# A change to a kernel

A Trainium2 kernel in raw Bass for eight cores. Each change is traced through the code before it is run; then its result is given, and at the end why.

## The inputs

From the reference program:

~~~python
kernel_name = 'mk_seq_preln_d1_jaxref_1024_ed2715'
def setup_inputs(seed: int = 0):
    np.random.seed(seed)
    _w = jnp.asarray
    def _L0_attn_setup():
        import jax, jax.numpy as jnp
        import numpy as np
        B, S, E, H = (2, 2048, 1024, 16)
        D = E // H
        key = jax.random.key(seed)
        ks = jax.random.split(key, 8)
        hidden_states = jax.random.normal(ks[0], (B, S, E), dtype=jnp.float32)
        Wq = jax.random.normal(ks[1], (E, E), dtype=jnp.float32) * 0.02
        Wk = jax.random.normal(ks[2], (E, E), dtype=jnp.float32) * 0.02
        Wv = jax.random.normal(ks[3], (E, E), dtype=jnp.float32) * 0.02
        bq = jnp.zeros((E,), jnp.float32)
        bk = jnp.zeros((E,), jnp.float32)
        bv = jnp.zeros((E,), jnp.float32)
        eye = jnp.eye(E, dtype=jnp.float32)
        Wfq = eye + jax.random.normal(ks[4], (E, E), dtype=jnp.float32) * 0.02
        Wfk = eye + jax.random.normal(ks[5], (E, E), dtype=jnp.float32) * 0.02
        bfq = jnp.zeros((E,), jnp.float32)
        bfk = jnp.zeros((E,), jnp.float32)
        return dict(hidden_states=hidden_states, Wq=Wq, bq=bq, Wk=Wk, bk=bk, Wv=Wv, bv=bv, Wfq=Wfq, bfq=bfq, Wfk=Wfk, bfk=bfk)
    _L0_attn_in = _L0_attn_setup()
    def _L0_ffn_setup():
        import jax, jax.numpy as jnp
        import numpy as np
        HIDDEN = 1024
        INNER = 4096
        def _weight_quant(w):
            scale = 1.0 / jnp.clip(jnp.mean(jnp.abs(w)), 1e-05)
            wq = jnp.clip(jnp.round(w * scale), -1.0, 1.0) / scale
            return w + jax.lax.stop_gradient(wq - w)
        def _act_quant(x):
            scale = 127.0 / jnp.clip(jnp.max(jnp.abs(x), axis=-1, keepdims=True), 1e-05)
            xq = jnp.clip(jnp.round(x * scale), -128.0, 127.0) / scale
            return x + jax.lax.stop_gradient(xq - x)
        def _bitlinear(x, w):
            return jnp.einsum('bsi,oi->bso', _act_quant(x), _weight_quant(w))
        key = jax.random.key(seed)
        k0, k1, k2, k3 = jax.random.split(key, 4)
        x = jax.random.normal(k0, (4, 2048, HIDDEN), dtype=jnp.float32)
        w_gate = jax.random.normal(k1, (INNER, HIDDEN), dtype=jnp.float32) / np.sqrt(HIDDEN)
        w_up = jax.random.normal(k2, (INNER, HIDDEN), dtype=jnp.float32) / np.sqrt(HIDDEN)
        w_down = jax.random.normal(k3, (HIDDEN, INNER), dtype=jnp.float32) / np.sqrt(INNER)
        return {'x': x, 'w_gate': w_gate, 'w_up': w_up, 'w_down': w_down}
    _L0_ffn_in = _L0_ffn_setup()
    _d = {
        "L0_attn_hidden_states": _L0_attn_in["hidden_states"],
        "L0_attn_Wq": _L0_attn_in["Wq"],
        "L0_attn_bq": _L0_attn_in["bq"],
        "L0_attn_Wk": _L0_attn_in["Wk"],
        "L0_attn_bk": _L0_attn_in["bk"],
        "L0_attn_Wv": _L0_attn_in["Wv"],
        "L0_attn_bv": _L0_attn_in["bv"],
        "L0_attn_Wfq": _L0_attn_in["Wfq"],
        "L0_attn_bfq": _L0_attn_in["bfq"],
        "L0_attn_Wfk": _L0_attn_in["Wfk"],
        "L0_attn_bfk": _L0_attn_in["bfk"],
        "L0_ffn_w_gate": _L0_ffn_in["w_gate"],
        "L0_ffn_w_up": _L0_ffn_in["w_up"],
        "L0_ffn_w_down": _L0_ffn_in["w_down"],
    }
    _x0 = _d["L0_attn_hidden_states"]
    _d["L0_attn_hidden_states"] = jax.random.normal(jax.random.fold_in(jax.random.key(seed), 1), (4, 4096, 1024), dtype=_x0.dtype)
    del _x0
    return _d
~~~

## The kernel

This version passes the check below. Parts that the changes do not touch are left out, as marked.

~~~python
import numpy as np
import ml_dtypes
import concourse.bass as bass
import concourse.mybir as mybir
from concourse.bass_utils import run_bass_kernel_spmd
from contextlib import ExitStack
F32 = mybir.dt.float32
F16 = mybir.dt.float16
BF16 = mybir.dt.bfloat16
I32 = mybir.dt.int32
F8 = mybir.dt.float8e4
AX = mybir.AxisListType.X
ALU = mybir.AluOpType
ACTF = mybir.ActivationFunctionType
bfd = ml_dtypes.bfloat16
D = 1024
CH = D // 128
DI = 4096
# ... lines 19 to 21 left out
TQ = 16
TKV = 32
NQ = TQ * 128
ROUND32 = 12582912.0
ROUND16 = 1536.0
DEFER = 5
NWST = 4
NWF = 3
LAG = 3
NXF = 6
class Token:
    def __init__(self, name):
        self.name = name
        self.sem = None
        self.val = None
class Program:
    COUNT = {"tensor": "cPE", "vector": "cDV", "scalar": "cAC",
# ... lines 39 to 44 left out
    def at(self, *name):
        if name not in self.tokens:
            self.tokens[name] = Token(name)
        return self.tokens[name]
    def put(self, eng, fn, after=(), done=None, sem=None):
        by = 16 if sem else 1
        sem = sem or (self.COUNT[eng] if done else None)
        if sem:
            self.count[sem] = self.count.get(sem, 0) + by
        if done:
            tok = self.at(*done)
            assert tok.val is None, done
            tok.sem, tok.val = sem, self.count[sem]
        self.lists[eng].append((fn, tuple(a for a in after if a), sem, by))
    def run(self, eng, e, sems):
        seen = {}
        for fn, after, sem, by in self.lists[eng]:
            need = {}
            for tok in after:
                assert tok.val is not None, tok.name
                if tok.val > seen.get(tok.sem, 0):
                    need[tok.sem] = max(need.get(tok.sem, 0), tok.val)
            seen.update(need)
            need = list(need.items())
# ... lines 69 to 71 left out
            if need:
                inst.wait_op(sems[need[-1][0]], need[-1][1], "sem-ge")
            if sem:
                inst.then_inc(sems[sem], by)
def build_nc():
    nc = bass.Bass("TRN2", target_bir_lowering=False,
                   dynamic_dma_scratch_size=1024)
    P = Program()
    at = P.at
    def ext(name, shape, dt=F32):
        return nc.dram_tensor(name, shape, dt, kind="ExternalInput")
    x_own, x_oth = ext("x_own", [NQ, D]), ext("x_oth", [NQ, D])
    w_in = {n: ext(n, [D, D]) for n in ("wk", "wfkT", "wvT", "wq", "wfqT")}
    bk8, bq8 = ext("bk8", [128, CH]), ext("bq8", [128, CH])
    b_in = {n: ext(n, [D]) for n in ("bfk", "bfq", "bv")}
    wg_in, wu_in = ext("wgT", [D, DI]), ext("wuT", [D, DI])
# ... lines 88 to 94 stand in the diff
        assert top[0] <= 229344, top[0]
        return top[0] - size
    def sb(name, n, dt, off):
        return nc.alloc_sbuf_tensor_at(name, [128, n], dt, offset=off)
    rSM = region(4096)
    rWG, rWU, rWC = region(32768), region(32768), region(32768)
    rWV, rXR, rLG = region(16384), region(16384), region(8192)
    rXT, rXH, rVS = region(16384), region(6144), region(4160)
    rBB, rKV, rTM = region(8192), region(2112), region(4096)
    rBV, rEL, rWS = region(4096), region(2048), region(8192 * NWST)
    rHQ = region(4096)
    identb = sb("identb", 128, BF16, rSM)
    identh = sb("identh", 128, F16, rSM + 256)
    ones = sb("ones", 128, F32, rSM + 512)
    b8 = sb("b8", 2 * CH, F32, rSM + 1024)
    cst = sb("cst", 8, F32, rSM + 1088)
    absc = sb("absc", 48, F32, rSM + 1152)
    msum = sb("msum", 16, F32, rSM + 1344)
# ... lines 113 to 119 stand in the diff
    rden = sb("rden", 16, F32, rSM + 1792)
    bn2 = sb("bn2", 12, F32, rSM + 1856)
    mv2 = sb("mv2", 2, F32, rSM + 1920)
    l2 = sb("l2", 16, F32, rSM + 1952)
    hmx = sb("hmx", 8, F32, rSM + 2016)
    hsc = sb("hsc", 32, F32, rSM + 2176)
    nw = sb("nw", 2, F32, rSM + 2112)
    lnv = sb("lnv", 4, F32, rSM + 2144)
    wnat = sb("wnat", CH * D, BF16, rWG)
    wfT = sb("wfT", CH * D, BF16, rWG + 16384)
    wg8 = sb("wg8", CH * DI, F8, rWG)
    stage = sb("stage", 8 * D, F32, rWU)
    wu8 = sb("wu8", CH * DI, F8, rWU)
    wcq = sb("wcq", CH * D, BF16, rWC)
    wck = sb("wck", CH * D, BF16, rWC + 16384)
    wd8 = sb("wd8", 32 * D, F8, rWC)
    wv = sb("wv", CH * D, BF16, rWV)
# ... lines 137 to 146 stand in the diff
    hqTb = sb("hqTb", DI, BF16, rBB)
    hqTc = sb("hqTc", 2 * D, BF16, rXT + 12288)
    hqTd = sb("hqTd", 2 * D, BF16, rHQ)
# ... lines 150 to 154 left out
    eld = [sb("eld0", D, BF16, rEL), sb("eld1", D, BF16, rVS)]
    bkc = sb("bkc", D, F32, rBB)
    bqc = sb("bqc", D, F32, rBB + 4096)
# ... lines 158 to 162 left out
    def hqT_at(t, c):
        if t % 3 < 2:
            b = (hqTa, hqTb)[t % 3]
        else:
            b, c = (hqTc, hqTd)[c // 16], c % 16
        return b, c * 128
# ... lines 169 to 175 left out
    ps = st.enter_context(nc.psum_tensor("ps", [128, 4096], F32))
# ... lines 177 to 179 left out
    T = ps[:, 2048:2560]
    Tb, Th = T.bitcast(BF16), T.bitcast(F16)
    KB = [ps[:, 2560:3072], ps[:, 3072:3584], ps[:, 3584:4096]]
    def pe(fn, after=(), done=None):
        P.put("tensor", fn, after, done)
    def dv(fn, after=(), done=None):
        P.put("vector", fn, after, done)
    def ac(fn, after=(), done=None):
        P.put("scalar", fn, after, done)
    def gp(fn, after=(), done=None):
# ... lines 190 to 195 stand in the diff
    chunks += [("wfkT", j, 512, 512, wfT) for j in range(CH)]
    chunks += [("wvT", j, 0, D, wv) for j in range(CH)]
# ... lines 198 to 203 left out
    def load_chunk(n):
        name, j, o, k, _ = chunks[n]
        sp(f"dS{n % 8}", stage[:, (n % 8) * D:(n % 8) * D + k],
# ... lines 207 to 210 left out
    def cast_chunk(n, engs="va"):
# ... lines 212 to 216 left out
        after = [at("chunk", n)]
        if n >= NV:
            after.append(at("BK"))
        if on_dve(n):
            dv(lambda e: e.tensor_copy(o_, i_), after, ("cast", n))
        else:
            ac(lambda e: e.activation(o_, i_, ACTF.Copy, bias=0.0, scale=1.0),
               after, ("cast", n))
# ... lines 225 to 233 left out
    units = [(1, w, u) for w in range(2) for u in range(16)]
# ... lines 235 to 237 left out
    units += own
    NA = len(units)
    units += [(1, 2, u) for u in range(8, 16)] + [(2, 2, u) for u in range(16)]
    unit_id = {k: n for n, k in enumerate(units)}
    wslot_of = [n % NWST if n < NA else (n - NA) % NWF
                for n in range(len(units))]
    before = {}
    for n, s in enumerate(wslot_of):
        earlier = [m for m in range(n) if wslot_of[m] == s]
        before[n] = at("unit", earlier[-1]) if earlier else None
    last_x = max(m for m in range(len(units)) if wslot_of[m] == NWST - 1)
# ... lines 249 to 251 left out
    def unit_load(n):
        ps_, w, u = units[n]
        dst = wslot(n)
        if w == 2:
            dst = dst.rearrange("p (c i) -> p c i", i=D)
        sp(f"dW{wslot_of[n]}", dst, unit_src(w, u), [before[n]], ("wld", n))
    def unit_gp(n):
        ps_, w, u = units[n]
        if ps_ == 2:
            b = wslot(n)
            gp(lambda e: e.tensor_scalar(
                b, b, msum[:, 4 + w:5 + w], ROUND32, op0=ALU.mult,
                op1=ALU.add), [at("wld", n), at("scale", w)], ("usc", n))
    def unit_ac(n):
        ps_, w, u = units[n]
        b = wslot(n)
        if ps_ == 1:
            k = 16 * w + u
            ac(lambda e: e.activation(
                b, b, ACTF.Abs, bias=0.0, scale=1.0,
                accum_out=absc[:, k:k + 1]), [at("wld", n)], ("unit", n))
        else:
            o = unit_dst(w, u)
            after = [at("usc", n)]
            if w == 0 and u == 0:
                after += [at("CQ", 8)]
            if w == 1 and u == 0:
                after += [at("cast", len(chunks) - 1),
                          at("cast", len(chunks) - 2)]
            if w == 2 and u == 0:
                after += [at("Q", TQ - 1)]
            ac(lambda e: e.activation(
                o, b, ACTF.Sign, bias=cst[:, 1:2], scale=1.0,
                saturate=False), after, ("unit", n))
    def mean_dv1(w):
        dv(lambda e: e.reduce_sum(msum[:, w:w + 1],
                                  absc[:, 16 * w:16 * w + 16], axis=AX),
           [at("unit", unit_id[1, w, 15])], ("msum", w))
    def mean_pe(w, tfree):
        pe(lambda e: e.matmul(T[:, 0:1], ones[...], msum[:, w:w + 1],
                              start=True, stop=True),
           [at("msum", w), tfree], ("MN", w))
    def mean_dv2(w):
        dv(lambda e: e.tensor_scalar(
            msum[:, 12 + w:13 + w], T[:, 0:1], 1.0 / (D * DI), EPS,
            op0=ALU.mult, op1=ALU.max), [at("MN", w)], ("mean", w))
        dv(lambda e: e.reciprocal(msum[:, 4 + w:5 + w],
                                  msum[:, 12 + w:13 + w]),
           [at("mean", w)], ("scale", w))
        f = 1.0 / 127.0 if w < 2 else 1.0
        dv(lambda e: e.tensor_scalar(
            msum[:, 8 + w:9 + w], msum[:, 12 + w:13 + w], f, None,
            op0=ALU.mult), [at("mean", w)], ("deq", w))
    slot_units = {}
    n0 = 0
    for i in range(TKV):
        left, slots = (32 - n0, TQ - i) if i < TQ else (NA - n0, TKV - i)
# ... lines 309 to 318 stand in the diff
        t, src = (i, x_oth) if i < TQ else (i - TQ, x_own)
        return src.ap()[t * 128:(t + 1) * 128, :]
    slot_q = {i: i - TQ for i in range(TQ, TKV - DEFER)}
    late_q = list(range(TQ - DEFER, TQ))
    cq_slot = {4 + m: m for m in range(9)}
    item_no = [0]
# ... lines 325 to 332 stand in the diff
            for c in range(CH):
                l_, r_ = lhs(c), rhs(c, h)
                pe(lambda e, h=h, c=c, l_=l_, r_=r_: e.matmul(
                    AB[b][:, 512 * h:512 * h + 512], l_, r_,
                    start=(c == 0), stop=(c == CH - 1)),
                   (list(after) + [bank_free[b], also_free[b]])
                   if h == 0 and c == 0 else (),
                   done if h == 1 and c == CH - 1 else None)
        bank_free[b] = freed
# ... lines 342 to 359 left out
    item("BK", brep_lhs(0), w_rhs(wfT), [at("brep", 0)], ("BK",), at("BKe"))
    t_free = [at("CKe", 4, 1)]
    def pe_xt(i):
        for c in range(CH):
            pe(lambda e, c=c: e.transpose(
                Tb[:, c * 128:(c + 1) * 128], xh[:, c * 128:(c + 1) * 128],
                identb[...]),
# ... lines 367 to 380 stand in the diff
            o = KB[pr // 3][:, PSTR * (pr % 3):PSTR * (pr % 3) + 129]
            pe(lambda e, pr=pr, o=o: e.matmul(
# ... lines 383 to 385 left out
                stop=(i == TKV - 1 and pr in (2, 5, 7))),
# ... lines 387 to 389 left out
    def pe_k(i):
        item(("K", i), x_lhs(i), w_rhs(wck),
             [at("XTe", i), at("CKe", 7, 1), at("CKe", 6, 1)],
             ("K", i), at("TK", i))
# ... lines 394 to 402 stand in the diff
                                           c * D + m * 128 + 128],
                 w_rhs(wfT), [cast_of("wq", 7), cast_of("wfqT", 7)],
                 ("CQ", m), at("CQe", m))
        else:
            item(("CQ", 8), brep_lhs(1), w_rhs(wfT), [at("brep", 1)],
                 ("CQ", 8), at("CQe", 8))
    pe_xt(0)
    pe_k(0)
    pe_xt(1)
# ... lines 412 to 419 stand in the diff
            pe_cq(cq_slot[i])
        if i in mean_at:
            mean_pe(mean_at[i], t_free[0])
            t_free[0] = at("mean", mean_at[i])
        if i == TKV - 1:
            pe_q(late_q[0])
        elif i:
            pe_k(i + 1)
        pe_kv(i)
# ... lines 429 to 435 stand in the diff
            pe(lambda e, k=k, pr=pr: e.matmul(
                bank[:, PSTR * k:PSTR * k + PSTR],
                eld[t % 2][:, pr * 128:pr * 128 + 128],
                kvs[:, pr * PSTR:pr * PSTR + PSTR],
                start=(k == 0), stop=(pr in (2, 5, 7))),
               [at("eld", t), at("kvs", 0), at("kvs", 2), free]
               if k == 0 else (),
               ("ctx", t, part) if pr in (2, 5, 7) else None)
    def pe_at(t):
        for c in range(CH):
            pe(lambda e, c=c: e.transpose(
                Th[:, c * 128:(c + 1) * 128], aq16[:, c * 128:(c + 1) * 128],
                identh[...]),
# ... lines 449 to 463 stand in the diff
            pe(lambda e, c=c, b=b, o=o: e.matmul(
# ... lines 465 to 484 stand in the diff
            pe(lambda e, c=c: e.matmul(
                out, a[:, c * 128:c * 128 + 128],
                w8[:, c * DI + 512 * oc:c * DI + 512 * oc + 512],
# ... lines 488 to 520 stand in the diff
        s = i % 4
        sp(f"dX{s}", xr[:, s * D:(s + 1) * D], xsrc(i),
           [at("XH", i - 4) if i >= 4 else None], ("x", i))
    def load_bias(n, dst, done):
        sp("dC1", dst[...], b_in[n].ap().rearrange("(a d) -> a d", a=1)
           .broadcast_to([128, D]), (), done)
    for n in range(8):
        load_chunk(n)
    sp("dC2", b8[:, 0:CH], bk8.ap())
    sp("dC2", b8[:, CH:2 * CH], bq8.ap(), (), ("b8",))
    for n in range(8, NK):
        load_chunk(n)
    sp("dC0", identb[...], id_b.ap())
    sp("dC0", identh[...], id_h.ap(), (), ("ids",))
    load_x(0)
    load_bias("bfk", bkc, None)
# ... lines 537 to 540 left out
    for n in range(NK + 4, NV):
        load_chunk(n)
# ... lines 543 to 551 stand in the diff
                load_chunk(n)
        if i + 4 < TKV:
# ... lines 554 to 566 stand in the diff
        elif t < NXF:
            free = at("unit", last_x)
        else:
            free = at("yst", t - NXF)
        s = t % NXF
        sp(f"dX{s}" if s < 4 else f"dF{s}", xf(t), xsrc(TQ + t), [free],
           ("x2in", t))
# ... lines 574 to 596 stand in the diff
            load_xf(t + 3)
    for t in range(TQ - LAG, TQ):
        store_y(t)
    P.put("sync", lambda e: e.nop(),
          [at("yst", t) for t in range(TQ - NXF, TQ)])
# ... lines 602 to 611 left out
    def ac_r(i):
        s = i % 4
        ac(lambda e: e.activation(
            lnv[:, s:s + 1], mv[:, 2 * s + 1:2 * s + 2], ACTF.Ln,
            bias=cst[:, 0:1], scale=1.0), [at("mv", i), at("memset")],
           ("lnv", i))
        ac(lambda e: e.activation(
            rr[:, s:s + 1], lnv[:, s:s + 1], ACTF.Exp, bias=0.0,
            scale=-0.5), [at("lnv", i)], ("r", i))
# ... lines 621 to 625 left out
           [at("r", i), at("XT", i - 1) if i else None], ("XH", i))
    def dv_xte(i):
# ... lines 628 to 662 stand in the diff
           [at("EK", i)], ("rz", i))
    def dv_cqe(m):
        b = AB[item_bank[("CQ", m)]]
        if m < 8:
            dv(lambda e: e.tensor_copy(wcq[:, m * D:(m + 1) * D], b),
               [at("CQ", m)], ("CQe", m))
        else:
            dv(lambda e: e.tensor_tensor(bqc[...], bqc[...], b, op=ALU.add),
               [at("CQ", m), at("biases")], ("CQe", m))
# ... lines 672 to 676 left out
    def cke(mi, h):
# ... lines 678 to 682 left out
        else:
            ac(lambda e: e.activation(o, b, ACTF.Copy, bias=0.0, scale=1.0),
# ... lines 685 to 707 left out
    dv(lambda e: e.tensor_tensor(bkc[...], bkc[...], AB[item_bank["BK"]],
                                 op=ALU.add),
# ... lines 710 to 720 left out
        cast_chunk(n)
    for i in range(TKV):
# ... lines 723 to 730 stand in the diff
        if i + 3 < TKV:
            dv_stats(i + 3)
        if i in mean_at:
            mean_dv1(mean_at[i])
# ... lines 735 to 740 stand in the diff
            dv_tk(i + 1)
        if i + 2 < TKV:
            dv_xte(i + 2)
    dv_tq(late_q[0])
    def kvs_evac(put, name):
        banks = (0,) if name == 0 else (1, 2)
        for b in banks:
            npr = 3 if b < 2 else 2
            pv = KB[b][:, 0:npr * PSTR].rearrange("p (c k) -> p c k", k=PSTR)
            kv = kvs[:, 3 * b * PSTR:(3 * b + npr) * PSTR].rearrange(
                "p (c k) -> p c k", k=PSTR)
            for h in range(2):
                p0 = 64 * h
                put(kv[p0:p0 + 64, :, p0:p0 + 64],
                    pv[p0:p0 + 64, :, p0:p0 + 64], None)
                put(kv[p0:p0 + 64, :, 128 + h:129 + h],
                    pv[p0:p0 + 64, :, 128:129],
# ... lines 758 to 763 stand in the diff
        r = rden[:, 6 * part:6 * part + 2 * npr]
        pv = bank[:, 0:npr * PSTR].rearrange("p (c k) -> p c k", k=PSTR)
        o = tmp[:, 384 * part:384 * part + npr * 128]
        x2 = xf(t, 384 * part, 384 * part + npr * 128)
        dv(lambda e: e.reciprocal(
            r.rearrange("p (c k) -> p c k", k=2), pv[:, :, 128:130]),
           [at("ctx", t, part)], ("rden", t, part))
        dv(lambda e: e.tensor_tensor(
            o.rearrange("p (c h k) -> p c h k", h=2, k=64),
            pv[:, :, 0:128].rearrange("p c (h k) -> p c h k", k=64),
            r.rearrange("p (c h k) -> p c h k", h=2, k=1)
            .broadcast_to([128, npr, 2, 64]), op=ALU.mult),
           [at("rden", t, part)], ("cm", t, part))
        dv(lambda e: e.tensor_tensor(x2, x2, o, op=ALU.add),
           [at("cm", t, part), at("xb", t)], ("x2", t, part))
    def rsqrt(y, t):
        v, q = nw[:, 0:1], nw[:, 1:2]
        dv(lambda e: e.tensor_scalar(v, mv2[:, 1:2], EPS, None, op0=ALU.add),
# ... lines 782 to 785 left out
        dv(lambda e: e.tensor_scalar(
            y.bitcast(I32), q.bitcast(I32), -1.0, float(0x5f3759df),
            op0=ALU.mult, op1=ALU.add), [at("nw", t, 1)], ("nw", t, 2))
        for k in range(3):
# ... lines 790 to 792 left out
            dv(lambda e: e.tensor_scalar(
                q, q, -0.5, 1.5, op0=ALU.mult, op1=ALU.add),
               [at("nw", t, 3 * k + 3)], ("nw", t, 3 * k + 4))
# ... lines 796 to 804 stand in the diff
                bn2[:, 6 * h:6 * h + 6], x2[:, 512 * h:512 * h + 512]),
               xall, ("bn2", t, h))
        dv(lambda e: e.bn_aggr(mv2[...], bn2[...]),
           [at("bn2", t, 0), at("bn2", t, 1)], ("mv2", t))
# ... lines 809 to 816 stand in the diff
        dv(lambda e: e.tensor_scalar(
            l2[:, s + 2:s + 3], l2[:, s + 1:s + 2], l2[:, s:s + 1], EPS,
            op0=ALU.mult, op1=ALU.max), [at("mx2", t), at("r2", t)],
           ("mxr", t))
        dv(lambda e: e.reciprocal(l2[:, s + 3:s + 4], l2[:, s + 2:s + 3]),
           [at("mxr", t)], ("imx", t))
        dv(lambda e: e.tensor_scalar(
            l2[:, s + 4:s + 5], l2[:, s + 3:s + 4], l2[:, s:s + 1], 127.0,
            op0=ALU.mult, op1=ALU.mult), [at("imx", t)], ("f2", t))
        for k in range(2):
            dv(lambda e, k=k: e.tensor_scalar(
                l2[:, s + 5 + k:s + 6 + k], l2[:, s + 2:s + 3],
                msum[:, 8 + k:9 + k], None, op0=ALU.mult),
               [at("mxr", t), at("deq", k)], ("sgu", t, k))
    def ac_aq(t):
        s = 8 * (t % 2)
        ac(lambda e: e.activation(
            aq16[...], tmp[...], ACTF.Copy, bias=ROUND16,
            scale=l2[:, s + 4:s + 5]),
           [at("f2", t), at("AT", t - 1) if t else None], ("aq16", t))
    def dv_aqt(t):
        s = t % 2
        dv(lambda e: e.tensor_scalar(
            aqT[:, s * D:(s + 1) * D], Th, -ROUND16, None, op0=ALU.add),
# ... lines 841 to 853 stand in the diff
            d = 8 * (t % 4)
            dv(lambda e: e.tensor_scalar(
                hsc[:, d + 3:d + 4], hsc[:, d + 1:d + 2], msum[:, 10:11],
                None, op0=ALU.mult), [at("hc", t), at("deq", 2)],
               ("dsc", t))
        dv(lambda e: e.scalar_tensor_tensor(
            x2, KB[1 + h], hsc[:, 8 * (t % 4) + 3:8 * (t % 4) + 4], x2,
            op0=ALU.mult, op1=ALU.add),
           [at("down", t, h), at("dsc", t)], ("y", t, h))
    def dv_h(t, oc):
        s, s2, k = 8 * (t % 2), 4 * (t % 2), oc // 2
        sl = silu[:, (oc % 2) * 512:(oc % 2) * 512 + 512]
        dv(lambda e: e.scalar_tensor_tensor(
            hmid[:, 512 * oc:512 * oc + 512], U[oc % 2], l2[:, s + 6:s + 7],
            sl, op0=ALU.mult, op1=ALU.mult),
           [at("U", t, oc), at("silu", t, oc), at("sgu", t, 1),
            at("hq", t - 1, k) if t else None], ("h", t, oc))
# ... lines 871 to 875 left out
    def dv_hscale(t):
# ... lines 877 to 882 left out
            op0=ALU.max, op1=ALU.mult), [at("hm", t)], ("hc", t))
# ... lines 884 to 912 stand in the diff
            bias=nm[:, i % 2:i % 2 + 1], scale=1.0,
            accum_out=zk[:, i % 2:i % 2 + 1]),
           [at("MK", i), at("KV", i - 2) if i >= 2 else None], ("EK", i))
    def ac_ve(i):
        s = i % 2
        b = AB[item_bank[("V", i)]]
        ac(lambda e: e.activation(
            vst[:, s * 1040:(s + 1) * 1040]
            .rearrange("p (c k) -> p c k", k=PSTR)[:, :, 0:128],
            b.rearrange("p (c k) -> p c k", k=128), ACTF.Copy, bias=0.0,
            scale=rz[:, s:s + 1]),
           [at("V", i), at("rz", i), at("KV", i - 2) if i >= 2 else None],
           ("VE", i))
        ac(lambda e: e.activation(
            vst[:, s * 1040:(s + 1) * 1040]
            .rearrange("p (c k) -> p c k", k=PSTR)[:, :, 128:129],
            rz[:, s:s + 1].rearrange("p (c k) -> p c k", c=1)
# ... lines 930 to 940 stand in the diff
        us = slot_units[i]
# ... lines 942 to 945 left out
        for n in us[0:1]:
            unit_ac(n)
        if i + 3 < TKV:
            ac_r(i + 3)
        if i in slot_q:
            ac_eq(slot_q[i])
        for n in us[1:]:
            unit_ac(n)
        if 0 < i < TKV - 1:
            ac_ek(i + 1)
    ac_eq(late_q[0])
# ... lines 957 to 971 stand in the diff
            silu[:, (oc % 2) * 512:(oc % 2) * 512 + 512], G[oc % 2],
# ... lines 973 to 1010 stand in the diff
        if i == TKV - 2:
# ... lines 1012 to 1021 stand in the diff
    with nc.Block() as blk:
        blk.tensor(lambda e: P.run("tensor", e, sems))
        blk.vector(lambda e: P.run("vector", e, sems))
        blk.scalar(lambda e: P.run("scalar", e, sems))
        blk.gpsimd(lambda e: P.run("gpsimd", e, sems))
        blk.sync(lambda e: P.run("sync", e, sems))
    st.close()
    return nc
def _layouts(inputs):
    def f32(n):
        return np.asarray(inputs[n], np.float32)
    hs = f32("L0_attn_hidden_states")
    B, S, _ = hs.shape
    half = S // 2
    base = {
        "wk": np.ascontiguousarray(f32("L0_attn_Wk")),
        "wfkT": np.ascontiguousarray(f32("L0_attn_Wfk").T),
        "wvT": np.ascontiguousarray(f32("L0_attn_Wv").T),
        "wq": np.ascontiguousarray(f32("L0_attn_Wq")),
        "wfqT": np.ascontiguousarray(f32("L0_attn_Wfq").T),
        "bk8": np.ascontiguousarray(f32("L0_attn_bk").reshape(CH, 128).T),
        "bq8": np.ascontiguousarray(f32("L0_attn_bq").reshape(CH, 128).T),
# ... lines 1044 to 1046 left out
        "wgT": np.ascontiguousarray(f32("L0_ffn_w_gate").T),
        "wuT": np.ascontiguousarray(f32("L0_ffn_w_up").T),
        "wdT": np.ascontiguousarray(f32("L0_ffn_w_down").T),
# ... lines 1050 to 1053 left out
    for c in range(2 * B):
        b, h = c // 2, c % 2
        m = dict(base)
        m["x_own"] = np.ascontiguousarray(hs[b, h * half:(h + 1) * half])
        m["x_oth"] = np.ascontiguousarray(hs[b, (1 - h) * half:(2 - h) * half])
        maps.append(m)
    return maps
def kernel(**inputs):
    nc = build_nc()
    res = run_bass_kernel_spmd(nc, _layouts(inputs), core_ids=list(range(8)))
# ... lines 1064 to 1070 left out
~~~

## The check

Each version is built for the chip and then run in the instruction-level simulator with its race detector on. The run must end, and the outputs must be finite and agree with the reference within bounds. A version can fail by a data race, a semaphore race, a deadlock, NaN or inf, wrong values, a read of memory that it has not written, or a refusal by the build. The simulator fills memory that was never written with NaN and refuses most reads of bytes that still belong to an earlier tile. The race detector takes semaphore waits and drains, with what follows from them, as order. Queue order serves between TensorE's matmuls and transposes, except in the row-tile case below; on another engine it does not order a compute instruction's write after an earlier compute instruction's read, whatever the distance. It also counts as data races, when nothing orders them, two engines on one PSUM bank and 32-partition quadrant, reads included; two matmuls from different row tiles of one tiling mode into one bank and quadrant; and two Pool instructions in which different Q7 cores both read or both write the same 16 partitions, the cores being counted from each operand's start partition. A wait on an engine's compute instruction covers its earlier compute instructions. Most reads of SBUF or PSUM bytes last written under another tensor's name are refused, padding included.

## Change 1, to the kernel above

~~~diff
--- before.py
+++ after.py
@@ -88,7 +88,8 @@
     wd_in = ext("wdT", [DI, D])
     id_b, id_h = ext("id_b", [128, 128], BF16), ext("id_h", [128, 128], F16)
     y_out = nc.dram_tensor("y", [NQ, D], F32, kind="ExternalOutput")
-    s_eqT = nc.dram_tensor("s_eqT", [NQ, D], BF16, kind="Internal")
+    s_eq = nc.dram_tensor("s_eq", [TQ * D, 128], BF16, kind="Internal")
+    s_hq = nc.dram_tensor("s_hq", [2 * DI, 128], BF16, kind="Internal")
     top = [1152]
     def region(size):
         top[0] += size
@@ -113,7 +114,7 @@
     bnst = sb("bnst", 4 * 12, F32, rSM + 1408)
     mv = sb("mv", 4 * 2, F32, rSM + 1600)
     rr = sb("rr", 4, F32, rSM + 1632)
-    nm = sb("nm", 4, F32, rSM + 1664)
+    nm = sb("nm", 8, F32, rSM + 1664)
     zk = sb("zk", 2, F32, rSM + 1696)
     rz = sb("rz", 2, F32, rSM + 1728)
     ks = sb("ks", 8, F32, rSM + 1760)
@@ -137,10 +138,12 @@
     hmid = sb("hmid", DI, F32, rWV)
     xr = sb("xr", 4 * D, F32, rXR)
     lg = sb("lg", 2 * D, F32, rLG)
+    lgb = sb("lgb", D, F32, rBB)
+    lgh = sb("lgh", D, F32, rHQ)
     hq16 = sb("hq16", DI, F16, rLG)
+    hqs = sb("hqs", DI, BF16, rLG)
     xT = sb("xT", 5 * D, BF16, rXT)
-    eq = sb("eq", D, BF16, rXT + 10240)
-    eqT = sb("eqT", 2 * D, BF16, rXT + 12288)
+    eq = sb("eq", 2 * D, BF16, rXT + 12288)
     brep = sb("brep", 2 * CH * 128, BF16, rXT + 12288)
     silu = sb("silu", 2 * 512, F32, rXT + 8192)
     hqTa = sb("hqTa", DI, BF16, rXT)
@@ -190,6 +193,11 @@
         P.put("gpsimd", fn, after, done)
     def sp(sem, out, in_, after=(), done=None):
         P.put("sync", lambda e: e.dma_start(out, in_), after, done, sem)
+    def spt(sem, out, in_, after=(), done=None):
+        P.put("sync", lambda e: e.dma_start(out, in_, transpose=True), after,
+              done, sem)
+    def acd(sem, out, in_, after=(), done=None):
+        P.put("scalar", lambda e: e.dma_start(out, in_), after, done, sem)
     chunks = []
     for j in range(CH):
         chunks += [("wk", j, 0, D, wnat), ("wfkT", j, 0, 512, wfT)]
@@ -309,10 +317,10 @@
         k = 0 if i < 3 else -(-left // slots)
         slot_units[i] = list(range(n0, n0 + k))
         n0 += k
-    ffn_units = {0: list(range(NA, NA + 8))}
-    for t in range(3):
-        a, b = NA + 8 + 16 * t // 3, NA + 8 + 16 * (t + 1) // 3
-        ffn_units[t + 1] = list(range(a, b))
+    ffn_units = {0: list(range(NA, NA + 5)),
+                 1: list(range(NA + 5, NA + 11)),
+                 2: list(range(NA + 11, NA + 17)),
+                 3: list(range(NA + 17, NA + 24))}
     unit_slot = {n: i for i, l in slot_units.items() for n in l}
     mean_at = {unit_slot[unit_id[1, w, 15]] + 1: w for w in range(2)}
     def xsrc(i):
@@ -325,8 +333,8 @@
     bank_free = [at("CKe", 1, 1), at("CKe", 3, 1)]
     also_free = [at("CKe", 0, 1), at("CKe", 2, 1)]
     item_bank = {}
-    def item(key, lhs, rhs, after, done, freed):
-        b = item_no[0] % 2
+    def item(key, lhs, rhs, after, done, freed, bank=None):
+        b = item_no[0] % 2 if bank is None else bank
         item_no[0] += 1
         item_bank[key] = b
         for h in range(2):
@@ -367,14 +375,6 @@
                [at("XH", i), at("ids"), t_free[0]] if c == 0 else (),
                ("XT", i) if c == CH - 1 else None)
         t_free[0] = at("XTe", i)
-    def pe_qt(t):
-        for c in range(CH):
-            pe(lambda e, c=c: e.transpose(
-                Tb[:, c * 128:(c + 1) * 128], eq[:, c * 128:(c + 1) * 128],
-                identb[...]),
-               [at("EQ", t), t_free[0]] if c == 0 else (),
-               ("QT", t) if c == CH - 1 else None)
-        t_free[0] = at("QE", t)
     def pe_kv(i):
         s = i % 2
         for pr in range(NPAIR):
@@ -394,9 +394,9 @@
     def pe_v(i):
         item(("V", i), x_lhs(i), w_rhs(wv),
              [cast_of("wvT", 6), cast_of("wvT", 7)], ("V", i), at("VC", i))
-    def pe_q(t):
+    def pe_q(t, bank=None):
         item(("Q", t), x_lhs(TQ + t), w_rhs(wcq), [at("CQe", 7)], ("Q", t),
-             at("TQ", t))
+             at("TQ", t), bank)
     def pe_cq(m):
         if m < 8:
             item(("CQ", m), lambda c: wnat[:, c * D + m * 128:
@@ -412,8 +412,6 @@
     pe_k(1)
     for i in range(TKV):
         pe_v(i)
-        if i - 1 in slot_q:
-            pe_qt(slot_q[i - 1])
         if i in slot_q:
             pe_q(slot_q[i])
         if i in cq_slot:
@@ -429,7 +427,6 @@
         if i + 2 < TKV:
             pe_xt(i + 2)
     pe_q(late_q[1])
-    pe_qt(late_q[0])
     def pe_ctx(t, part, bank, free):
         prs = range(3 * part, min(3 * part + 3, NPAIR))
         for k, pr in enumerate(prs):
@@ -449,15 +446,6 @@
                [at("aq16", t), t_free[0]] if c == 0 else (),
                ("AT", t) if c == CH - 1 else None)
         t_free[0] = at("aqT", t)
-    def pe_ht(t, g):
-        for c in range(CH):
-            cc = g * CH + c
-            pe(lambda e, c=c, cc=cc: e.transpose(
-                Th[:, c * 128:(c + 1) * 128],
-                hq16[:, cc * 128:cc * 128 + 128], identh[...]),
-               [at("hq", t, g), t_free[0]] if c == 0 else (),
-               ("HT", t, g) if c == CH - 1 else None)
-        t_free[0] = at("hqT", t, g)
     def pe_down(t, h):
         for c in range(32):
             b, o = hqT_at(t, c)
@@ -465,20 +453,17 @@
                 KB[1 + h], b[:, o:o + 128],
                 wd8[:, c * D + 512 * h:c * D + 512 * h + 512],
                 start=(c == 0), stop=(c == 31)),
-               [at("hqT", t, c // 8), at("unit", len(units) - 1),
-                at("y", t - 1, h) if t else None],
+               [at("hqT", t, c // 16), at("unit", len(units) - 1),
+                at("y", t - 1, h) if t else at("cm", 0, 1 + h)],
                ("down", t, h) if c == 31 else None)
-    gfree = {0: [at("TQ", TQ - 2), at("TQ", TQ - 1)]}
-    gfree[1] = gfree[0]
-    ufree = dict(gfree)
     for p in range(3):
         pe_ctx(0, p, KB[p], None)
     pe_q(late_q[2])
-    pe_qt(late_q[1])
-    pe_q(late_q[3])
-    pe_qt(late_q[2])
-    pe_q(late_q[4])
+    pe_q(late_q[3], 0)
+    pe_q(late_q[4], 1)
     pe_at(0)
+    gfree = {0: [at("TQ", late_q[3])], 1: [at("TQ", late_q[3])]}
+    ufree = {0: [at("TQ", late_q[4])], 1: [at("TQ", late_q[4])]}
     def pe_half(t, oc, out, w8, after, done):
         a = aqT[:, (t % 2) * D:(t % 2 + 1) * D]
         for c in range(CH):
@@ -488,33 +473,29 @@
                 start=(c == 0), stop=(c == CH - 1)),
                after if c == 0 else (), done if c == CH - 1 else None)
     WL = unit_id[2, 1, 15]
+    CB = [KB[0], T, KB[0]]
     for t in range(TQ):
-        if t == 1:
-            mean_pe(2, t_free[0])
-            t_free[0] = at("mean", 2)
         for oc in range(8):
             b = oc % 2
             pe_half(t, oc, G[b], wg8,
                     gfree[b] + [at("aqT", t), at("unit", WL)], ("G", t, oc))
             pe_half(t, oc, U[b], wu8, ufree[b], ("U", t, oc))
             gfree[b], ufree[b] = [at("silu", t, oc)], [at("h", t, oc)]
-            if t == 0 and oc < 2:
-                pe_qt(late_q[3 + oc])
-            if t >= 1 and oc < 4:
-                pe_ht(t - 1, oc)
-            if t + 1 < TQ and 1 <= oc <= 3:
-                free = at("cm", t + 1, oc - 2) if oc > 1 else at("cm", t, 2)
-                pe_ctx(t + 1, oc - 1, KB[0], free)
+            if t == 1 and oc == 3:
+                mean_pe(2, t_free[0])
+                t_free[0] = at("mean", 2)
+            if t + 1 < TQ and oc == 0:
+                pe_ctx(t + 1, 0, CB[0], at("cm", t, 2))
+                pe_ctx(t + 1, 1, CB[1], t_free[0])
+                t_free[0] = at("cm", t + 1, 1)
+            if t + 1 < TQ and oc == 1:
+                pe_ctx(t + 1, 2, CB[2], at("cm", t + 1, 0))
+            if t + 1 < TQ and oc == 6:
+                pe_at(t + 1)
         if t >= LAG:
             pe_down(t - LAG, 0)
-        if t + 1 < TQ:
-            pe_at(t + 1)
-        if t >= LAG:
             pe_down(t - LAG, 1)
     for t in range(TQ - LAG, TQ):
-        if t == TQ - 1:
-            for g in range(4):
-                pe_ht(t, g)
         pe_down(t, 0)
         pe_down(t, 1)
     def load_x(i):
@@ -543,9 +524,6 @@
     load_x(3)
     load_bias("bfq", bqc, None)
     load_bias("bv", bvb, ("biases",))
-    def store_eq(t):
-        sp(f"dE{t % 2}", s_eqT.ap()[t * 128:(t + 1) * 128, :],
-           eqT[:, (t % 2) * D:(t % 2 + 1) * D], [at("QE", t)], ("eqs", t))
     for i in range(TKV):
         if i < 4:
             for n in range(NV + 4 * i, NV + 4 * i + 4):
@@ -554,13 +532,11 @@
             load_x(i + 4)
         for n in slot_units[i]:
             unit_load(n)
-        if i - 2 in slot_q:
-            store_eq(slot_q[i - 2])
     def load_eld(t):
         free = (at("ctx", t - 2, 2) if t >= 2 else
                 (at("KV", TKV - 1) if t == 1 else None))
-        sp(f"dL{t % 2}", eld[t % 2][...], s_eqT.ap()[t * 128:(t + 1) * 128, :],
-           [at("eqs", t), free], ("eld", t))
+        spt(f"dL{t % 2}", eld[t % 2][...], s_eq.ap()[t * D:(t + 1) * D, :],
+            [at("eqs", t), free], ("eld", t))
     def load_xf(t):
         if t < 4:
             free = at("XH", TKV - 4 + t)
@@ -574,23 +550,39 @@
     def store_y(t):
         sp(f"dY{t % NXF}", y_out.ap()[t * 128:(t + 1) * 128, :], xf(t),
            [at("y", t, 0), at("y", t, 1)], ("yst", t))
+    def move_hq(t, h):
+        r = s_hq.ap()[(t % 2) * DI + 2048 * h:(t % 2) * DI + 2048 * h + 2048, :]
+        sp(f"dH{h}", r.rearrange("(c n) k -> n c k", n=128),
+           hqs[:, 2048 * h:2048 * h + 2048].rearrange(
+               "p (c k) -> p c k", k=128),
+           [at("hqs", t, 2 * h), at("hqs", t, 2 * h + 1),
+            at("hqT", t - 2, h) if t >= 2 else None], ("hst", t, h))
+    def load_hq(t, h):
+        r = s_hq.ap()[(t % 2) * DI + 2048 * h:(t % 2) * DI + 2048 * h + 2048, :]
+        b, o = hqT_at(t, 16 * h)
+        spt(f"dG{h}", b[:, o:o + 2048], r,
+            [at("hst", t, h), at("down", t - 3, 1) if t >= 3 else None,
+             at("Q", TQ - 1), at("EQ", TQ - 1), at("eqs", TQ - 1),
+             at("eqs", TQ - 2)], ("hqT", t, h))
+    late_units = [n for t in range(4) for n in ffn_units[t]]
+    for n in late_units[:NWF]:
+        unit_load(n)
     load_eld(0)
     for t in range(4):
         load_xf(t)
     load_eld(1)
-    late_units = [n for t in range(4) for n in ffn_units[t]]
-    for n in late_units[:NWF]:
-        unit_load(n)
-    for t in late_q:
-        store_eq(t)
     load_xf(4)
     load_xf(5)
     for t in range(TQ):
         if t + 2 < TQ:
             load_eld(t + 2)
         for n in ffn_units.get(t, []):
-            if n >= NA + NWF:
-                unit_load(n)
+            if n + NWF < len(units):
+                unit_load(n + NWF)
+        for h in range(2):
+            move_hq(t, h)
+        for h in range(2):
+            load_hq(t, h)
         if t >= LAG:
             store_y(t - LAG)
         if NXF <= t + 3 < TQ:
@@ -628,35 +620,34 @@
         s = i % 5
         dv(lambda e: e.tensor_copy(xT[:, s * D:(s + 1) * D], Tb),
            [at("XT", i)], ("XTe", i))
-    def dv_qte(t):
-        s = t % 2
-        dv(lambda e: e.tensor_copy(eqT[:, s * D:(s + 1) * D], Tb),
-           [at("QT", t), at("eqs", t - 2) if t >= 2 else at("CQ", 8)],
-           ("QE", t))
-    def dv_logits(key, col, lgi, bias, after, done, done_max, between=None):
+    def dv_logits(key, o, bias, after, done):
         b = AB[item_bank[key]]
-        o = lg[:, lgi * D:(lgi + 1) * D]
         dv(lambda e: e.tensor_tensor(o, b, bias[...], op=ALU.add),
            after, done)
-        if between:
-            between(0)
+    def dv_max(o, col, after, done):
         dv(lambda e: e.reduce_max(nm[:, col:col + 1], o, axis=AX,
-                                  negate=True), [at(*done)], done_max)
+                                  negate=True), after, done)
     def dv_tk(i):
-        dv_logits(("K", i), i % 2, 0, bkc,
+        o = lg[:, 0:D]
+        dv_logits(("K", i), o, bkc,
                   [at("K", i), at("BKe"), at("EK", i - 1) if i else None],
-                  ("TK", i), ("MK", i))
-    def dv_tq(t, between=None):
-        k = t % 2 if t in late_q else 1
-        if t not in late_q or t == late_q[0]:
-            prev = [at("EQ", t - 1) if t else None, at("EK", TKV - 1)
-                    if t in late_q else None]
-        else:
-            prev = [at("EQ", max(t - 2, late_q[0] - 1)),
-                    at("EK", TKV - 1)]
-        dv_logits(("Q", t), 2 + t % 2, k, bqc,
-                  [at("Q", t), at("CQe", 8)] + prev, ("TQ", t), ("MQ", t),
-                  between)
+                  ("TK", i))
+        dv_max(o, i % 2, [at("TK", i)], ("MK", i))
+    lg1 = lg[:, D:2 * D]
+    lq_at = {t: (lg1, [at("EQ", t - 1) if t else None])
+             for t in range(TQ - DEFER + 1)}
+    lq_at[late_q[1]] = (lg[:, 0:D], [at("EK", TKV - 1)])
+    lq_at[late_q[2]] = (lgb[...], [at("TK", TKV - 1)])
+    lq_at[late_q[3]] = (lg1, [at("EQ", late_q[0])])
+    lq_at[late_q[4]] = (lgh[...], [])
+    def dv_tq(t):
+        o, free = lq_at[t]
+        dv_logits(("Q", t), o, bqc, [at("Q", t), at("CQe", 8)] + free,
+                  ("TQ", t))
+    def dv_mq(t):
+        dv_max(lq_at[t][0], 2 + t % 6,
+               [at("TQ", t), at("EQ", t - 6) if t >= 6 else None],
+               ("MQ", t))
     def dv_rz(i):
         s = i % 2
         dv(lambda e: e.reciprocal(rz[:, s:s + 1], zk[:, s:s + 1]),
@@ -723,8 +714,6 @@
         dv_rz(i)
         if i + 2 < TKV:
             dv_xh(i + 2)
-        if i - 1 in slot_q:
-            dv_qte(slot_q[i - 1])
         if i < 4:
             for n in range(NV + 4 * i, NV + 4 * i + 4):
                 cast_chunk(n, "v")
@@ -735,6 +724,7 @@
             mean_dv2(mean_at[i])
         if i in slot_q:
             dv_tq(slot_q[i])
+            dv_mq(slot_q[i])
         if i in cq_slot:
             dv_cqe(cq_slot[i])
         if 0 < i < TKV - 1:
@@ -758,6 +748,7 @@
                     ("kvs", b) if h and b in (0, 2) else None)
     kvs_evac(lambda o, i_, done: dv(
         lambda e: e.tensor_copy(o, i_), [at("KV", TKV - 1)], done), 0)
+    dv_mq(late_q[0])
     dv_tq(late_q[1])
     def dv_ctx(t, part, bank):
         npr = 3 if part < 2 else 2
@@ -796,9 +787,8 @@
             dv(lambda e: e.tensor_tensor(y, y, q, op=ALU.mult),
                [at("nw", t, 3 * k + 4)],
                ("nw", t, 3 * k + 5) if k < 2 else ("r2", t))
-    def dv_ln2(t):
+    def dv_ln2a(t):
         x2 = xf(t)
-        s = 8 * (t % 2)
         xall = [at("x2", t, p) for p in range(3)]
         for h in range(2):
             dv(lambda e, h=h: e.bn_stats(
@@ -809,8 +799,12 @@
         dv(lambda e: e.tensor_scalar(
             tmp[...], x2, mv2[:, 0:1], None, op0=ALU.subtract),
            [at("mv2", t), at("aq16", t - 1) if t else None], ("xc", t))
+    def dv_ln2b(t):
         if t:
+            s = 8 * (t % 2)
             rsqrt(l2[:, s:s + 1], t)
+    def dv_ln2c(t):
+        s = 8 * (t % 2)
         dv(lambda e: e.tensor_reduce(
             l2[:, s + 1:s + 2], tmp[...], axis=AX, op=ALU.max,
             apply_absolute_value=True), [at("xc", t)], ("mx2", t))
@@ -841,13 +835,12 @@
            [at("AT", t)], ("aqT", t))
     for p in range(3):
         dv_ctx(0, p, KB[p])
-    dv_qte(late_q[0])
-    dv_ln2(0)
+    dv_ln2a(0)
     dv_tq(late_q[2])
-    dv_qte(late_q[1])
+    dv_ln2c(0)
     dv_tq(late_q[3])
-    dv_qte(late_q[2])
-    dv_tq(late_q[4], dv_aqt)
+    dv_aqt(0)
+    dv_tq(late_q[4])
     def dv_y(t, h):
         x2 = xf(t, 512 * h, 512 * h + 512)
         if h == 0:
@@ -884,29 +877,35 @@
         dv(lambda e: e.reciprocal(hsc[:, s + 2:s + 3], hsc[:, s + 1:s + 2]),
            [at("hc", t)], ("hs", t))
     for t in range(TQ):
-        if t == 1:
-            mean_dv1(2)
-            mean_dv2(2)
         for oc in range(8):
             dv_h(t, oc)
             if t == 0 and oc < 2:
-                dv_qte(late_q[3 + oc])
-            if t + 1 < TQ and 1 <= oc <= 3:
-                dv_ctx(t + 1, oc - 1, KB[0])
-            if t + 1 < TQ and oc == 4:
-                dv_ln2(t + 1)
+                dv_mq(late_q[1 + 2 * oc])
+                dv_mq(late_q[2 + 2 * oc])
+            if t == 1 and oc == 3:
+                mean_dv1(2)
+                mean_dv2(2)
+            if t + 1 < TQ:
+                if oc == 0:
+                    dv_ctx(t + 1, 0, CB[0])
+                    dv_ctx(t + 1, 1, CB[1])
+                if oc == 1:
+                    dv_ctx(t + 1, 2, CB[2])
+                if oc == 2:
+                    dv_ln2a(t + 1)
+                if oc == 3:
+                    dv_ln2b(t + 1)
+                if oc == 4:
+                    dv_ln2c(t + 1)
+                if oc == 6:
+                    dv_aqt(t + 1)
         dv_hscale(t)
         if t >= LAG:
             dv_y(t - LAG, 0)
-        if t + 1 < TQ:
-            dv_aqt(t + 1)
-        if t >= LAG:
             dv_y(t - LAG, 1)
-    for t in range(TQ - LAG, TQ - 1):
+    for t in range(TQ - LAG, TQ):
         dv_y(t, 0)
         dv_y(t, 1)
-    dv_y(TQ - 1, 0)
-    dv_y(TQ - 1, 1)
     def ac_ek(i):
         ac(lambda e: e.activation(
             ek[:, (i % 2) * D:(i % 2 + 1) * D], lg[:, 0:D], ACTF.Exp,
@@ -930,11 +929,16 @@
             .broadcast_to([128, NPAIR, 1]), ACTF.Copy, bias=0.0, scale=1.0),
            (), ("VC", i))
     def ac_eq(t):
-        k = t % 2 if t in late_q else 1
+        k = t % 2
         ac(lambda e: e.activation(
-            eq[...], lg[:, k * D:(k + 1) * D], ACTF.Exp,
-            bias=nm[:, 2 + t % 2:3 + t % 2], scale=1.0),
-           [at("MQ", t), at("QT", t - 1) if t else None], ("EQ", t))
+            eq[:, k * D:(k + 1) * D], lq_at[t][0], ACTF.Exp,
+            bias=nm[:, 2 + t % 6:3 + t % 6], scale=1.0),
+           [at("MQ", t), at("eqs", t - 2) if t >= 2 else at("CQ", 8)],
+           ("EQ", t))
+        acd(f"dE{k}", s_eq.ap()[t * D:(t + 1) * D, :].rearrange(
+            "(c n) k -> n c k", n=128),
+            eq[:, k * D:(k + 1) * D].rearrange("p (c k) -> p c k", k=128),
+            [at("EQ", t)], ("eqs", t))
     ac_ek(0)
     ac_ek(1)
     for i in range(TKV):
@@ -957,15 +961,12 @@
     kvs_evac(lambda o, i_, done: ac(
         lambda e: e.activation(o, i_, ACTF.Copy, bias=0.0, scale=1.0),
         [at("KV", TKV - 1), at("memset")], done), 2)
-    ac_eq(late_q[1])
     ac(lambda e: e.activation(lnv[:, 0:1], mv2[:, 1:2], ACTF.Ln,
                               bias=cst[:, 0:1], scale=1.0),
        [at("mv2", 0)], ("lnv2",))
     ac(lambda e: e.activation(l2[:, 0:1], lnv[:, 0:1], ACTF.Exp, bias=0.0,
                               scale=-0.5), [at("lnv2")], ("r2", 0))
     ac_aq(0)
-    for t in late_q[2:]:
-        ac_eq(t)
     def ac_silu(t, oc):
         s = 8 * (t % 2)
         ac(lambda e: e.activation(
@@ -973,38 +974,47 @@
             ACTF.Silu, bias=0.0, scale=l2[:, s + 5:s + 6]),
            [at("G", t, oc), at("sgu", t, 0),
             at("h", t, oc - 2) if oc >= 2 else
-            at("h", t - 1, oc + 6) if t else
-            (at("QT", TQ - 1) if oc else None)],
+            at("h", t - 1, oc + 6) if t else at("Q", late_q[2])],
            ("silu", t, oc))
-    def ac_hqt(t, g):
-        b, o = hqT_at(t, 8 * g)
-        ac(lambda e: e.activation(
-            b[:, o:o + D], Th, ACTF.Copy, bias=-ROUND16, scale=1.0),
-           [at("HT", t, g), at("eqs", TQ - 1), at("eqs", TQ - 2),
-            at("down", t - 3, 1) if t >= 3 else None], ("hqT", t, g))
     def ac_hq(t, g):
         s = 8 * (t % 4)
         ac(lambda e: e.activation(
             hq16[:, g * D:(g + 1) * D], hmid[:, g * D:(g + 1) * D],
             ACTF.Copy, bias=ROUND16, scale=hsc[:, s + 2:s + 3]),
-           [at("hs", t), at("HT", t - 1, 3) if t else None], ("hq", t, g))
+           [at("hs", t)] + ([at("hst", t - 1, g // 2)] if t else
+                            [at("EQ", TQ - 4), at("EQ", TQ - 2)]),
+           ("hq", t, g))
     for t in range(TQ):
         us = ffn_units.get(t, [])
+        early = 0 < t <= LAG
         for oc in range(8):
-            ac_silu(t, oc)
-            if t >= 1 and oc < 4:
-                ac_hqt(t - 1, oc)
-            if t + 1 < TQ and oc == 6:
+            if early and oc < 2:
+                ac_hq(t - 1, 2 * oc)
+                if oc == 0:
+                    ac_hq(t - 1, 1)
+                    ac_silu(t, 0)
+                else:
+                    ac_silu(t, 1)
+                    ac_hq(t - 1, 3)
+            else:
+                ac_silu(t, oc)
+            if t == 0 and oc == 1:
+                for q in late_q[1:]:
+                    ac_eq(q)
+            if t + 1 < TQ and oc == 5:
                 ac_aq(t + 1)
-            for n in us[oc:oc + 1]:
-                unit_ac(n)
-        for g in range(4):
-            ac_hq(t, g)
-    for g in range(4):
-        ac_hqt(TQ - 1, g)
+            if oc and us[oc - 1:oc]:
+                unit_ac(us[oc - 1])
+        if t >= LAG:
+            for g in range(4):
+                ac_hq(t, g)
     def gp_xb(t):
         gp(lambda e: e.tensor_tensor(xf(t), xf(t), bvb[...], op=ALU.add),
            [at("x2in", t), at("biases")], ("xb", t))
+    def gp_hqs(t, g):
+        gp(lambda e: e.tensor_scalar(
+            hqs[:, g * D:(g + 1) * D], hq16[:, g * D:(g + 1) * D],
+            -ROUND16, None, op0=ALU.add), [at("hq", t, g)], ("hqs", t, g))
     for i in range(TKV):
         for n in slot_units[i]:
             unit_gp(n)
@@ -1012,10 +1022,15 @@
             gp_xb(0)
     gp_xb(1)
     for t in range(TQ):
+        if t:
+            for g in range(4):
+                gp_hqs(t - 1, g)
         if t + 2 < TQ:
             gp_xb(t + 2)
         for n in ffn_units.get(t, []):
             unit_gp(n)
+    for g in range(4):
+        gp_hqs(TQ - 1, g)
     names = sorted(P.count)
     for n in names:
         sems[n] = st.enter_context(nc.semaphore(n))
~~~

### Trace

1. The hunks, in order.
- s_eqT becomes s_eq [16*1024,128]; s_hq [8192,128] is new.
- nm grows to 8 floats. lgb (rBB), lgh (rHQ) and hqs (rLG) are new; eq is two slots at rXT+12288; eqT goes.
- spt (transposing DMA on sync) and acd (DMA on the scalar queue) are new.
- ffn_units becomes 5/6/6/7; item takes a bank.
- pe_qt and pe_ht go. down waits on hqT(t, c//16). ctx moves to KB[0], T, KB[0]; pe_at and mean_pe move.
- store_eq goes; move_hq (dH) and load_hq (dG) arrive; unit loads run NWF ahead.
- DVE splits logits from max and ln2 into a/b/c. ACT issues the eq store and reorders hq. Pool gains gp_hqs.

2. Space and layout. nm spans 1664 to 1696, where zk starts. eq ends at 12288+4096=16384, the size of rXT. lgb and lgh are 4096 B, inside rBB and rHQ. hqs is 4096*2=8192 B, which is rLG. No region grows.

3. Is the transposed data right? The store puts eq[n, c*128+k] at row c*128+n, column k. The transposing load gives eld[k, c*128+n], which is the stationary operand that ctx reads per pair. For hq, row 2048h+c*128+n goes to b[k, o+c*128+n], and `hqT_at(t, 16 * h)` gives o=0 or 2048 in hqTa/hqTb, or the start of hqTc/hqTd. The operands are 2-byte, the destination is SBUF and the issuer is HWDGE. All transposes are on SP, so the Trainium skill's warning in "DMA: Bandwidth & Descriptors" about two transposing streams does not apply.

4. Logit buffers. late_q is 11..15. Q12 in lg0 waits EK(31). Q13 in lgb waits TK(31), the last reader of bkc. Q14 in lg1 waits EQ(11). lgh has no earlier user. nm column 2+t%6 waits EQ(t-6). hq(0,g) overwrites lg after EQ(12) and EQ(14). load_hq waits Q(15), EQ(15), eqs(14) and eqs(15), which covers xT, bqc, lgb, lgh and eq. These are ordered.

5. silu occupies rXT+8192..12288, so it overlaps xT slot 4. Tile 29 (29%5=4) is Q13's input, and silu(0,·) waits `at("Q", late_q[2])`. The upper half has no other owner now.

6. eq slots. EQ(t) waits eqs(t-2), or CQ(8) for brep. The store waits EQ(t). dE{k} is therefore advanced again only after the previous store on it has been waited for.

7. PSUM. ctx(t+1,0) in KB[0] waits cm(t,2); part 2 waits cm(t+1,0). Part 1 in T waits aqT(t), and pe_at(t+1) waits cm(t+1,1), or the mean in t=1. KB[1] and KB[2] for down(0) wait cm(0,1) and cm(0,2). Q14 goes to AB[0] after that bank's last free token, Q15 to AB[1]. G waits only TQ14 and U only TQ15. The definitions of G and U are in left-out lines, so this closes only if G lies in AB[0] and U in AB[1].

8. tmp. cm(t+1,0) writes it after aqt(t), which waited AT(t), hence aq16(t). mx2(t) was waited for by mxr(t). The order holds.

9. Deadlock, t=0. Sync loads NA+3..NA+7, needing units NA..NA+4, all in ACT t=0. It then waits for hqs(0), which Pool does first in t=1 after hq(0,·), which ACT issues at oc 0 and 1 of t=1. In t=1, mean_dv1(2) at oc=3 needs unit NA+7, issued by ACT at oc=3 after silu(1,3). mean_pe follows U(1,3). Pool's NA+8 then gets its scale before ACT's oc=4. In t=3 the units are NA+17..NA+23 at oc 1..7, with the last loads NA+20..NA+23. down(0,0) at the end of PE t=3 needs NA+23 and hqT(0), both reachable. At t=4, load_xf(6) has followed store_y(0). No cycle appears.

10. hq16 and hqs alias. Pool converts g in place. hq(t,g) waits hst(t-1,g//2), and that DMA had waited for both Pool writes of its half. DMA reads use the name hqs that Pool wrote. This also orders dH{h}: move(t+1,h) needs hqs(t+1,2h), hence hq(t+1,2h), hence hst(t,h).

11. Does dG{h} have the same order? `load_hq(t, h)` uses `f"dG{h}"` for every t, so dG0 and dG1 each serve 16 DMAs. Its waits are hst(t,h), down(t-3,1) and the Q/EQ/eqs tokens. For a wait on dG0 itself to order load_hq(1,0), something must already have waited for hqT(0,0), at dG0 >= 16. move_hq(1,0) waits hqs(1,·) only, as t<2. hqs(1) leads to hq(1,0), then hst(0,0), not to hqT(0,0). load_eld(3) waits ctx(1,2), and the unit loads wait units. The first waiters for hqT(0,0) are move_hq(2,0) and down(0,0) at the end of PE t=3. Both come after load_hq(1,0) is issued, or are unordered with it.

12. Middle trip t=7. load_hq(7,0) waits hst(7,0), whose move had waited hqT(5,0); down(4,1) implies hqT(4). None of these is a wait for hqT(6,0). So, if nothing else orders them, loads 6 and 7 may both be in flight on dG0, and the wait for value 16*7=112 by move_hq(8,0) or down(6,0) could be met by increments from load 7. At the last trip, the same question stands for loads 14 and 15.

13. Could the shared SP queue close it? The same skill page says completion is not FIFO per issuing engine, and that two DMAs in flight on one semaphore can fill each other's count; one semaphore per in-flight slot is needed. By that page, being on one queue is thus no substitute for a wait on the completion semaphore. The other rings hold: dL waits ctx(t-2) after eld(t-2), dW waits the unit, dX/dF wait yst, and dE and dH are as above. dG has no such wait for its predecessor. In ordinary timing the loads are a whole tile apart, so values would likely come out right, but the detector counts order, not distance.

14. Weighing. Values, space and deadlock close on the printed lines; G/U placement rests on unseen ones. If the order on dG0/dG1 is missing, it is missing on every schedule from tile 1 on, and the forecast is a semaphore race there. The remaining doubt is whether the detector treats same-queue DMA increments as ordered.

Verdict before the run: it fails with a semaphore race (chance of passing: 30 in 100).

### Result

The version deadlocked.

~~~text
DeadlockException: Deadlock detected!
simulate(): machine quiescent with 10 timeline(s) still parked — deadlock:
  Core 0: SP waits for ACT, ACT waits for PL, PL waits for SP.
  Core 0: SP is stuck at I-7852 (DMACopy, kernel.py:195): cAC (Sem100) is 273 and must be >= 274. ACT I-7201 (Activation, kernel.py:291) would add 1, but ACT is stuck at it; 241 more instructions would add to it.
  Core 0: ACT is stuck at I-7201 (Activation, kernel.py:291): cGP (Sem102) is 31 and must be >= 33. PL I-7591 (TensorTensor, kernel.py:1012) would add 1, but comes 1 instruction after I-7590, where PL is stuck; 96 more instructions would add to it.
  Core 0: PL is stuck at I-7590 (EventSemaphore, just before kernel.py:1012): dX0 (Sem129) is 128 and must be >= 144. SP I-7854 (DMACopy, kernel.py:195) would add 16, but comes 2 instructions after I-7852, where SP is stuck; 2 more instructions would add to it.
  Core 0: DVE is stuck at I-5913 (Reciprocal, kernel.py:759): cPE (Sem103) is 169 and must be >= 170. PE I-2175 (Matmult, kernel.py:433) would add 1, but comes 4 instructions after I-2171, where PE is stuck; 355 more instructions would add to it.
  Core 0: PE is stuck at I-2171 (EventSemaphore, just before kernel.py:433): dL0 (Sem115) is 0 and must be >= 16. SP I-7853 (DmaTransposeAnt, kernel.py:197) would add 16, but comes 1 instruction after I-7852, where SP is stuck;
~~~

## Trying a fix

No step found this cycle. SP stops at I-7852, the DMA before eld(0) (I-7853) and x2in(0) (I-7854). In code order it is `unit_load(n)` for NA+2, whose `before` token is an ACT unit: cAC 274, I-7201. ACT needs that unit's Pool scaling, cGP 33. Pool has 31 and stops at `gp_xb(0)`, placed inside the loop at `i == TKV - 2`, waiting for dX0 144 from I-7854. The change set this off by hoisting `late_units[:NWF]` above `load_xf(0)`. PE and DVE only follow; the message's end is cut. A repair must take `gp_xb(0)` off the remaining scalings' path. Moving it after the loop keeps the early weight loads. The possible different fault of steps 11 and 12 would be met by making each dG load wait for its predecessor on that semaphore.

~~~diff
--- before.py
+++ after.py
@@ -562,5 +562,6 @@
         b, o = hqT_at(t, 16 * h)
         spt(f"dG{h}", b[:, o:o + 2048], r,
-            [at("hst", t, h), at("down", t - 3, 1) if t >= 3 else None,
+            [at("hst", t, h), at("hqT", t - 1, h) if t else None,
+             at("down", t - 3, 1) if t >= 3 else None,
              at("Q", TQ - 1), at("EQ", TQ - 1), at("eqs", TQ - 1),
              at("eqs", TQ - 2)], ("hqT", t, h))
@@ -1019,6 +1020,5 @@
         for n in slot_units[i]:
             unit_gp(n)
-        if i == TKV - 2:
-            gp_xb(0)
+    gp_xb(0)
     gp_xb(1)
     for t in range(TQ):
~~~

Pool can now finish every scaling in the loop before it needs x2in(0), so ACT frees the slot and SP reaches eld(0) and x2in(0). Only ctx(0)'s residual add needs xb(0), and it comes later. The dG wait names a DMA that SP issued a tile earlier, so it adds no cycle and orders the increments. No space changes. The bank placement of G and U in left-out lines and the long untested second phase remain the risks. Chance of passing: 72 in 100.

The patched version passed the check.

The pass confirms that the printed deadlock is gone; a chip was not tried. Moving `gp_xb(0)` cures it and keeps the early weight loads, at the price of adding the bias to tile 0 later. The added `at("hqT", t - 1, h)` was not run alone, and no message reported a dG race, so "different fault" is not proven. It makes each transposing load wait for its predecessor. Taking `gp_xb(0)` off that path was not the only possible repair: with `load_xf(0)` ahead of the hoisted unit loads, SP would issue x2in(0) before it stops at the wait of NA+2.

## Why change 1 failed

The rule that decides is program order: an instruction stopped at the head of an engine's list blocks all behind it, and every edge of a cycle counts, queue edges included. It comes from the message and from the in-order lists that `P.put` builds. The Trainium skill, "Debugging Trainium Hangs", names unsatisfiable semaphore waits as a cause of hangs. Before the change, the loads that Pool and PE needed stood ahead of `late_units[:NWF]`. A chip would hang too.

For the dG wait the rule is the semaphore one: an increment that a wait did not count is safe if ordered after that wait or after the increments it counted. The printed lines gave `load_hq(t + 1, h)` no explicit wait on `hqT(t, h)`.

The trace in hindsight. Step 9 ended "No cycle appears" but began at `NA+3..NA+7`, and step 1 reduced the moved block to "unit loads run NWF ahead". No step visited the three prologue loads. Printed code allowed the suspicion: follow `before[n]` to `unit_ac`, its `usc` to Pool's loop, and `gp_xb(0)` there back to a load behind the hoisted ones. The order of `own` is in left-out lines, so it is the message that shows that the unit which NA+2 waits for is scaled after `gp_xb(0)`. Step 14 repeated the error of step 9 when it said that deadlock closes on the printed lines, and its verdict named a semaphore race where the run deadlocked.

Steps 11 to 14 forecast a semaphore race on dG0 and dG1. The first run stopped before any dG load, and the patched version adds the wait on the predecessor, so neither run shows whether the checker would have reported it. Harm on a chip was not run either.

To carry over. When a waiting DMA is moved ahead of other DMAs on one issuing queue, list what each overtaken load feeds and check whether the moved load's wait depends on it through any chain of waits and program order, here Pool's `gp_xb(0)` ahead of the last `unit_gp`. Include the prologue, not only the loop trips.
